# A change to a kernel

A Trainium2 kernel in raw Bass. Each change is traced through the code before it is run; then its result is given, and at the end why.

## The inputs

From the reference program:

~~~python
kernel_name = 'mk_flamingo_gated_d4_seqx_r8_b01a31'
~~~

The reference program's inputs, by name, type and shape:

~~~text
x: float32 [2, 512, 128]
ctx_768: float32 [2, 154, 96]
mask_1x1xSxS2_bk0: bool [1, 1, 512, 154]
g_xattn: float32 [4]
g_ffn: float32 [4]
L0_xattn_Wq: float32 [128, 1024]
L0_xattn_Wk: float32 [96, 1024]
L0_xattn_Wv: float32 [96, 1024]
L0_xattn_Wo: float32 [1024, 128]
L0_xattn_bo: float32 [128]
L0_ffn_weight: float32 [128, 128]
L0_ffn_bias: float32 [128]
L1_xattn_ln_gamma: float32 [128]
L1_xattn_ln_beta: float32 [128]
L1_xattn_Wq: float32 [128, 1024]
L1_xattn_Wkv: float32 [96, 2048]
L1_xattn_Wo: float32 [1024, 128]
L1_xattn_bo: float32 [128]
L1_ffn_sim_matrix: float32 [128, 16]
L1_ffn_gates: float32 [16]
L1_ffn_q_proj: float32 [16, 128, 64]
L1_ffn_k_proj: float32 [16, 128, 64]
L1_ffn_v_proj: float32 [16, 128, 64]
L1_ffn_o_proj: float32 [16, 64, 128]
L2_xattn_Wq: float32 [128, 128]
L2_xattn_Wk: float32 [128, 96]
L2_xattn_Wv: float32 [128, 96]
L2_xattn_Wo: float32 [128, 128]
L2_xattn_bo: float32 [128]
L2_ffn_shared_up: float32 [2, 64, 128]
L2_ffn_shared_down: float32 [2, 128, 64]
L2_ffn_routed_up: float32 [16, 64, 128]
L2_ffn_routed_down: float32 [16, 128, 64]
L2_ffn_router_w: float32 [16, 128]
L3_xattn_w_q: float32 [128, 128]
L3_xattn_b_q: float32 [128]
L3_xattn_w_k: float32 [96, 128]
L3_xattn_b_k: float32 [128]
L3_xattn_w_v: float32 [96, 128]
L3_xattn_b_v: float32 [128]
L3_xattn_w_o: float32 [128, 128]
L3_xattn_b_o: float32 [128]
L3_ffn_W_r: float32 [128, 128]
L3_ffn_W_k: float32 [128, 128]
L3_ffn_W_v: float32 [128, 128]
L3_ffn_mu_r: float32 [128]
L3_ffn_mu_k: float32 [128]
~~~

## The kernel

This version passes the check below. Parts that the changes do not touch are left out, as marked.

~~~python
import numpy as np
import concourse.bass as bass
from concourse import mybir
from concourse.alu_op_type import AluOpType as ALU
F32 = mybir.dt.float32
BF16 = mybir.dt.bfloat16
F16 = mybir.dt.float16
FP8 = mybir.dt.float8e4
U8 = mybir.dt.uint8
ACT = mybir.ActivationFunctionType
AX = mybir.AxisListType
P = 128
B, SEQ, C = 2, 512, 128
TILES = B * SEQ // P
TPB = SEQ // P
KEYS, KPAD = 154, 160
KREM = KPAD - P
CTX = 96
NE = 16
LN_EPS = 1e-5
LOWEST = -1e30
MASKED_ROW = 1e29
HEADS = [16, 16, 4, 16]
DIM = [64, 64, 32, 8]
UNITS = [h // 4 for h in HEADS]
UNIT0 = [TILES * sum(UNITS[:l]) for l in range(4)]
SCALE = [1.0 / float(np.sqrt(np.float32(d))) for d in DIM]
# ... lines 28 to 31 left out
    at = 0
    for name, n in items:
        table[name] = (at, n)
# ... lines 35 to 53 left out
def build(nc, x, w128, w96, rows, mask, cf32, cbf, out):
# ... lines 55 to 60 left out
    X = sb("X", [P, TILES, C])
# ... lines 62 to 68 left out
    tg = sb("tg", [P, 8])
    bo_tg = sb("bo_tg", [P, 4, C])
    half = sb("half", [P, 1])
    G = [sb(f"G{s}", [P, B, 16, KEYS]) for s in range(2)]
    VOM = [sb(f"VOM{s}", [P, B, 16, C]) for s in range(2)]
    VOR = [sb(f"VOR{s}", [P, B, 4, C]) for s in range(2)]
    WOM = sb("WOM", [P, 4 * C])
    V3S = sb("V3S", [P, B, 2, C])
    KT = sb("KT", [P, 2, B, KPAD])
    VT = sb("VT", [P, 3, B, KPAD])
# ... lines 79 to 82 left out
    xn = sb("xn", [P, 2, C])
    st6f = sb("st6f", [P, 2, 6])
    mvf = sb("mvf", [P, 2, 2])
    vef = sb("vef", [P, 2, 1])
    rstdf = sb("rstdf", [P, 2, 1])
    xf = sb("xf", [P, 2, C])
    xT = sb("xT", [P, 2, C])
    qT = sb("qT", [P, 2, C])
# ... lines 91 to 104 left out
    YT = sb("YT", [P, B, 1 + SEQ])
# ... lines 106 to 122 left out
    psum = nc.alloc_psum_tensor("psum", [P, 8, 512], F32)
    bank = [psum[:, i, :] for i in range(8)]
    def w(name, n=None, off=0):
        at, size = W128[name]
        at += GROUP_SHIFT[max(i for i in range(4) if at >= GROUP_AT[i])]
        return w128_sb[:, at + off:at + off + (size if n is None else n)]
    def wc(name, n=None, off=0):
        at, size = W96[name]
        return w96_sb[0:CTX, at + off:at + off + (size if n is None else n)]
    at = W96["wk0"][0]
    ys, PC, PCT, ge = (w96_sb[:, at + i * 2 * SEQ:at + (i + 1) * 2 * SEQ].rearrange("p (s n) -> p s n", s=2) for i in range(4))
    def row(name):
        at, size = ROWS[name]
        return rows_sb[:, at:at + size]
    ident = cf_sb[:, 0:P]
# ... lines 138 to 160 left out
    S = {n: sem(n) for n in names}
    def ln_index(l, t, second=False):
        return [0, 8, 24, 32][l] + (2 * t + second if l == 1 else t)
# ... lines 164 to 167 left out
    def pool_ln(pool, n):
        pool.wait_ge(S["mvs"], n + 1)
        pool.tensor_scalar(ve[:, n % 2, :], mv[:, n % 2, 1:2], LN_EPS, 1.0, ALU.add, ALU.mult).then_inc(S["ves"], 1)
        pool.wait_ge(S["ves"], n + 1)
        pool.tensor_tensor(rstd[:, n % 2, :], ve[:, n % 2, :], half[:, :], ALU.pow).then_inc(S["rstds"], 1)
    def dve_ln_apply(dve, n, src, dst):
        dve.wait_ge(S["rstds"], n + 1)
        dve.tensor_scalar(dst, src, mv[:, n % 2, 0:1], rstd[:, n % 2, :], ALU.subtract, ALU.mult).then_inc(S["lnout"], 1)
    def dve_f_stats(dve, l, t):
        n = TILES * l + t
        if l == 0:
            dve.wait_ge(S["xupd"], 2 + t + 1)
        else:
            dve.wait_ge(S["xupd"], XUPD[l] + t + 3)
        dve.bn_stats(st6f[:, n % 2, :], X[:, t, :]).then_inc(S["fstats"], 1)
        dve.wait_ge(S["fstats"], n + 1)
        dve.bn_aggr(mvf[:, n % 2, :], st6f[:, n % 2, :]).then_inc(S["fmvs"], 1)
    def pool_f_ln(pool, l, t):
        n = TILES * l + t
        pool.wait_ge(S["fmvs"], n + 1)
        pool.tensor_scalar(vef[:, n % 2, :], mvf[:, n % 2, 1:2], LN_EPS, 1.0, ALU.add, ALU.mult).then_inc(S["fves"], 1)
        pool.wait_ge(S["fves"], n + 1)
        pool.tensor_tensor(rstdf[:, n % 2, :], vef[:, n % 2, :], half[:, :], ALU.pow).then_inc(S["frstds"], 1)
# ... lines 191 to 198 left out
        dve.tensor_scalar(xf[:, n % 2, :], X[:, t, :], mvf[:, n % 2, 0:1], rstdf[:, n % 2, :], ALU.subtract, ALU.mult).then_inc(S["flnout"], 1)
    bank6_read = [(S["vom_sb"], 16)]
    def bank6(pe, sem_name, count):
        pe.wait_ge(*bank6_read[0])
        bank6_read[0] = (S[sem_name], count)
# ... lines 204 to 315 left out
    def dve_pre16(dve):
# ... lines 317 to 322 left out
        for n in range(2 * HEAD2):
# ... lines 324 to 327 left out
            for j in range(2):
                last = dve.tensor_copy(VOM[l][:, :, 2 * blk + j, :], bank[4 + 2 * j][:, 0:B * C].rearrange("p (b c) -> p b c", b=B))
# ... lines 330 to 335 left out
    def pe_pre1_kv(pe, l):
# ... lines 337 to 350 left out
        for b in range(B):
            for j in range(4):
                mm = pe.matmul(bank[3][32 * j:32 * j + 32, (2 * b + 1) * C:(2 * b + 2) * C], wc("ctx", KREM, b * KPAD + P), wc("wv3"),
                               start=True, stop=True)
        mm.then_inc(S["kv_psum"], 1)
    def pe_pre1_unit(pe, l, k):
# ... lines 357 to 365 left out
        for j in range(4):
            mm = pe.matmul(bank[3][32 * j:32 * j + 32, 0:C], VT[:, n % 2, b, P:KPAD], WOM[:, j * C:(j + 1) * C], start=True, stop=True)
        mm.then_inc(S["vo_psum"], 1)
    def act_pre1_kv(act, l):
        n = KV0[l]
        act.wait_ge(S["kv_psum"], n + 1)
        bias = w("bk3") if l == 3 else 0.0
        act.activation(KT[:, n % 2, :, :], bank[2][:, 0:B * KPAD].rearrange("p (b k) -> p b k", b=B), ACT.Identity,
                       bias=bias).then_inc(S["kt_sb"], 1)
# ... lines 375 to 390 left out
    def pool_pre1_g2(pool):
        n = KV0[2]
        pool.wait_ge(S["kt_sb"], n + 1)
        for b in range(B):
            last = pool.tensor_tensor(G[0][:, b, 0:4, :], KT[:, n % 2, b, 0:KEYS].unsqueeze(1).to_broadcast([P, 4, KEYS]),
                                      hm2.unsqueeze(2).to_broadcast([P, 4, KEYS]), ALU.mult)
        last.then_inc(S["g_sb"], 1)
    K3 = [G[1][:, b, 0:8, :] for b in range(B)]
# ... lines 399 to 401 left out
    def pool_pre1_3(pool):
# ... lines 403 to 409 left out
        for b in range(B):
            last = pool.tensor_tensor(V3[b], V3S[:, b, 0, :].rearrange("p (r d) -> p r d", r=4).unsqueeze(2).to_broadcast([P, 4, 4, 32]),
# ... lines 412 to 414 left out
        for b in range(B):
            pool.tensor_tensor(K3R[b].rearrange("p (j k) -> p j k", j=4)[:, :, 0:KEYS - P],
                               K3[b][:, 0:4, P:KEYS], K3[b][:, 4:8, P:KEYS], ALU.add)
            last = pool.tensor_tensor(V3R[b], V3S[:, b, 1, :].rearrange("p (r d) -> p r d", r=4),
# ... lines 419 to 426 left out
    def pe_scores(pe, l, t, g):
# ... lines 428 to 437 left out
        for i in range(2):
            dst = sview(u)[i][:, 0:2 * KEYS]
            h = 4 * g + 2 * i
            mm = pe.matmul(dst, lhs, G[l % 2][:, t // TPB, h:h + 2, :], start=True, stop=(l != 1))
            if l == 1:
                mm = pe.matmul(dst, identb, maskb[:, t % TPB, :].unsqueeze(1).to_broadcast([P, 2, KEYS]),
                               start=False, stop=True)
        mm.then_inc(S["scores"], 1)
    def dve_max(dve, l, t, g):
# ... lines 447 to 449 left out
        last = dve.tensor_reduce((nmr if l == 1 else nm)[:, u % 2, :].rearrange("p (i h) -> p i h", i=2),
                                 psum[:, 2 * (u % 2):2 * (u % 2) + 2, 0:2 * KEYS].rearrange("p i (h k) -> p i h k", h=2), AX.X, ALU.max, negate=True)
        if l == 1:
            last.then_inc(S["rawmax"], 1)
            dve.wait_ge(S["rawmax"], u - UNIT0[1] + 1)
            last = dve.tensor_scalar(nm[:, u % 2, :], nmr[:, u % 2, :], MASKED_ROW, None, ALU.min)
        last.then_inc(S["negmax"], 1)
    def act_exp(act, l, t, g, half):
# ... lines 458 to 462 left out
        for j in (2 * half, 2 * half + 1):
            a = act.activation(E[:, u % 2, j, 0:KEYS], sview(u)[j // 2][:, (j % 2) * KEYS:(j % 2 + 1) * KEYS], ACT.Exp,
                               bias=nm[:, u % 2, j:j + 1], accum_out=rs[:, u % 2, j:j + 1])
# ... lines 466 to 505 left out
    def pool_xbias(pool, l, t):
        n = ln_index(l, t)
        pool.wait_ge(S["lnout"], n + 1)
        if l == 0 and t == 0:
            pool.wait_ge(S["botg_ready"], 4)
        pool.tensor_tensor(X[:, t, :], X[:, t, :], bo_tg[:, l, :], ALU.add).then_inc(S["xbias"], 1)
# ... lines 512 to 523 left out
    def dve_a_stats(dve, l, t):
        if xready(l, t):
            dve.wait_ge(S["f0_upd"] if l == 1 else S["xupd"], xready(l, t))
        elif t == 0:
            dve.wait_ge(in_x, 16)
        dve_ln_stats(dve, ln_index(l, t), X[:, t, :])
    def dve_a_apply(dve, l, t):
        n = ln_index(l, t)
        a = TILES * l + t
        dve.wait_ge(S["xt_psum"], a + 1)
        dve_ln_apply(dve, n, X[:, t, :], xn[:, t % 2, :])
        if l == 1:
            dve.wait_ge(S["lnout"], n + 1)
            dve_ln_stats(dve, n + 1, xn[:, t % 2, :])
# ... lines 538 to 593 left out
    bq_s = sb("bq_s", [P, 1])
    table = sb("table", [P, 1])
    def prepare(eng, kind, layers, i):
        per = UNITS[layers[0]]
        for p in ([i % 4] if per == 4 else (3, 2, 1, 0)):
            at, tile = divmod(i // 4 + 1 if per == 4 else i + 5 - p, TILES)
            if 0 <= at < len(layers):
                l = layers[at]
                if kind == "dve":
                    (dve_a_stats, dve_a_apply, dve_a_apply2, nothing)[p](eng, l, tile)
                if kind == "pool" and p == 0:
                    pool_a(eng, l, tile)
                if l == 2 and p == 3 and tile >= 2:
                    continue
                if kind == "pe":
                    ((nothing, nothing, nothing, pe_xT) if l == 1 else (nothing, nothing, pe_xT, pe_q))[p](eng, l, tile)
                if kind == "act":
                    ((nothing, nothing, nothing, act_xT) if l == 1 else (nothing, nothing, act_xT, act_q))[p](eng, l, tile)
# ... lines 612 to 658 left out
        at = GATE[(l, b)]
# ... lines 660 to 751 left out
    def pe_y(pe, l, t):
        k = TILES * (l - 1) + t
        pe.wait_ge(S["flnout"], TILES * l + t + 1)
        bank6(pe, "y_sb", k + 1)
        pe.transpose(bank[6][:, 0:P], xf[:, t % 2, :], ident).then_inc(S["y_psum"], 1)
    def act_y(act, l, t):
        k = TILES * (l - 1) + t
        b, i = divmod(t, TPB)
        act.wait_ge(S["y_psum"], k + 1)
        act.activation(YT[:, b, 1 + i * P:1 + (i + 1) * P], bank[6][:, 0:P], ACT.Copy).then_inc(S["y_sb"], 1)
        if l == 1:
            if k >= 1:
                act.wait_ge(S["sq"], k)
            act.activation(ub[:, 0, :], xf[:, t % 2, :], ACT.Square, accum_out=ss[:, b, i, :]).then_inc(S["sq"], 1)
# ... lines 766 to 768 left out
    def pe_logits(pe, l, b):
# ... lines 770 to 773 left out
        pe.wait_ge(S["y_sb"], TILES * (l - 1) + TPB * (b + 1))
        bank6(pe, "gate", GATE_READ[m])
        for i in range(TPB):
            mm = pe.matmul(bank[6][:, i * NE:(i + 1) * NE], YT[:, b, 1 + i * P:1 + (i + 1) * P], weights, start=True, stop=True)
        mm.then_inc(S["lg_psum"], 1)
    GATE_READ = [1, 14, 28, 34]
    def dve_split(dve, m):
# ... lines 781 to 786 left out
        dve.tensor_tensor(left[:, :, :], src, parts[0], ALU.subtract).then_inc(S["t3_step"], 1)
# ... lines 788 to 790 left out
        dve.tensor_tensor(parts[2], left[:, :, :], parts[1], ALU.subtract).then_inc(S["rw_ready"], 1)
    rwT_psum = bank[6][0:96, 0:SEQ // 2].bitcast(BF16)
    def pe_rwT(pe, m):
        pe.wait_ge(S["rw_ready"], m + 1)
        bank6(pe, "rwt_sb", m + 1)
        for i in range(TPB):
            mm = pe.transpose(rwT_psum[:, i * P:(i + 1) * P], RW3[:, m % 2, i, :], identb)
        mm.then_inc(S["rwt_psum"], 1)
    T3_READ = [0, 0, 2 * NE + 8, 2 * NE + 16]
    def act_rwT(act, m):
# ... lines 801 to 803 left out
        act.activation(T3[:, m % 2, :], rwT_psum, ACT.Copy).then_inc(S["rwt_sb"], 1)
# ... lines 805 to 810 left out
    def gate_links(dve, at):
        step = [at]
        def link(ins):
            step[0] += 1
            ins.then_inc(S["gate"], 1)
            dve.wait_ge(S["gate"], step[0])
        return link
    def dve_gate1a(dve, b, part):
        link = gate_links(dve, 13 * b + (0, 3, 6)[part])
        lg, _, rp, fb, hard = (gt[i][:, :, :] for i in range(5))
# ... lines 821 to 828 left out
        if part == 1:
            for i in range(TPB):
                last = dve.max(m8[:, i, :], gt[0][:, i, :])
            link(last)
            link(dve.tensor_copy(mr[:, :, 0:2], m8[:, :, 0:2]))
            for i in range(TPB):
                last = dve.match_replace(gt[2][:, i, :], mr[:, i, :], gt[0][:, i, :], -3e38)
# ... lines 836 to 842 left out
    def dve_gate1b(dve, b):
# ... lines 844 to 848 left out
        dve.reciprocal(col[2][:, :, :], col[1][:, :, :]).then_inc(S["cr"], 1)
# ... lines 850 to 852 left out
    def act_gate1(act, b):
        act.wait_ge(S["gate"], 13 * b + 3)
        act.activation(gt[1][:, :, :], gt[6][:, :, :], ACT.Exp).then_inc(S["gate_act"], 1)
# ... lines 856 to 881 left out
    def pe_f1_qkv(pe, b):
# ... lines 883 to 885 left out
        for e in range(NE):
# ... lines 887 to 898 left out
            if e % 2:
                if b and e == 1:
                    pe.wait_ge(S["vt1_sb"], b)
                for i in range(2):
                    mm = pe.matmul(bank[5][64 * i:64 * i + 64, :], w("v", 64, 64 * (e - 1 + i)), weighted[(r - 1 + i) % 4],
                                   start=(e == 1), stop=(e == NE - 1))
                mm.then_inc(S["qkv_psum"], 1)
# ... lines 906 to 909 left out
    def dve_f1_qkv(dve, b):
        if b == 0:
            dve.tensor_tensor(stack, ident[:, 0:64], ident[:, 64:128], ALU.add).then_inc(S["stack"], 1)
        for e in range(NE):
# ... lines 914 to 917 left out
            dve.tensor_tensor(weighted[r % 4], YT[:, b, 1:], rbank(r)[:, :], ALU.mult).then_inc(S["ys_ready"], 1)
# ... lines 919 to 928 left out
    def act_f1_qkv(act, b):
# ... lines 930 to 938 left out
        act.activation(q1[:, :], bank[4][0:64, :], ACT.Copy, scale=0.125).then_inc(S["q1_sb"], 1)
        act.activation(vT, bank[5][:, :], ACT.Copy).then_inc(S["vt1_sb"], 1)
    def pe_f1_slot(pe, b, s):
        if s == 0:
# ... lines 943 to 946 left out
            for i in range(TPB):
                mm = pe.matmul(bank[1][:, 64 * i:64 * i + 64], vT[:, i * P:(i + 1) * P], stack, start=True, stop=True)
            mm.then_inc(S["v_psum"], 1)
        if 0 <= s - 3 < TPB:
            pe_f1_turn(pe, b, s - 3)
        if 0 <= s - 2 < TPB:
# ... lines 953 to 957 left out
            for j in range(i + 1):
                mm = pe.matmul(bank[7][:, 0:64], PCT[:, k % 2, j * P:(j + 1) * P], v1[:, j, :], start=(j == 0), stop=(j == i))
            mm.then_inc(S["ca_psum"], 1)
        if 0 <= s - 1 < TPB:
# ... lines 962 to 968 left out
            for j in range(i + 1):
                mm = pe.transpose(bank[1][:, j * P:(j + 1) * P], PC[:, k % 2, j * P:(j + 1) * P], ident)
            mm.then_inc(S["ct_psum"], 1)
# ... lines 972 to 979 left out
    def pe_f1_turn(pe, b, i):
# ... lines 981 to 983 left out
        pe.transpose(bank[6][:, 0:P], adup[:, :, :], ident).then_inc(S["at_psum"], 1)
    def dve_f1_slot(dve, b, s):
# ... lines 986 to 990 left out
        if 0 <= s - 2 < TPB:
# ... lines 992 to 994 left out
            dve.reciprocal(col[2][:, i, :], col[1][:, i, :]).then_inc(S["cr"], 1)
# ... lines 996 to 1001 left out
        if s < TPB:
            k = TPB * b + s
            dve.wait_ge(S["cs"], k + 1)
            dve.tensor_reduce(col[3][:, s, :], bank[0][:, 0:(s + 1) * P], AX.X, ALU.max, negate=True).then_inc(S["cmax"], 1)
    def act_f1_slot(act, b, s):
        if 0 <= s - 3 < TPB:
            i = s - 3
            act.wait_ge(S["at_psum"], TPB * b + i + 1)
            act.activation(aT[b][:, i * P:(i + 1) * P], bank[6][:, 0:P], ACT.Copy).then_inc(S["at_sb"], 1)
        if 0 <= s - 1 < TPB:
# ... lines 1012 to 1016 left out
            act.activation(PCT[:, k % 2, 0:(i + 1) * P], bank[1][:, 0:(i + 1) * P], ACT.Copy).then_inc(S["ct_sb"], 1)
        if s < TPB:
# ... lines 1019 to 1022 left out
            act.activation(PC[:, k % 2, 0:(s + 1) * P], bank[0][:, 0:(s + 1) * P], ACT.Exp, bias=col[3][:, s, :],
# ... lines 1024 to 1053 left out
    def pe_f1_out(pe, o):
        b, e = divmod(o, 8)
# ... lines 1056 to 1064 left out
        for i in range(TPB):
            mm = pe.matmul(bank[5 - b][:, i * C:(i + 1) * C], ys[:, o % 2, i * P:(i + 1) * P], w("o", 128, 128 * e),
                           start=(e == 0 and i == 0), stop=(e == 7), skip_group_check=True)
        mm.then_inc(S["o_psum"], 1)
    def dve_f1_out(dve, o):
        b, e = divmod(o, 8)
# ... lines 1071 to 1078 left out
        dve.tensor_tensor(ys[:, o % 2, :], aT[b], rbank(r)[:, :], ALU.mult).then_inc(S["ys_ready"], 1)
# ... lines 1080 to 1082 left out
    def dve_xupd_batch(dve, b, gate, src=5):
        dve.scalar_tensor_tensor(X[:, TPB * b:TPB * (b + 1), :], bank[src][:, :].rearrange("p (t c) -> p t c", t=TPB),
                                 tg[:, gate:gate + 1], X[:, TPB * b:TPB * (b + 1), :], ALU.mult, ALU.add).then_inc(S["xupd"], 1)
    def dve_gate2a(dve, b):
# ... lines 1087 to 1090 left out
        link(dve.tensor_reduce(col[0][:, :, 0], lgp, AX.X, ALU.max))
        link(dve.tensor_tensor(gt[0][:, :, :], lgp, col[0][:, :, :].to_broadcast([P, TPB, NE]), ALU.subtract))
    def dve_gate2b(dve, b, part):
        m = 2 + b
        link = gate_links(dve, 26 + 6 * b + (2, 4)[part])
        if part == 0:
            dve.wait_ge(S["gate_act"], m + 1)
            link(dve.tensor_reduce(col[1][:, :, 0], gt[1][:, :, :], AX.X, ALU.add))
            dve.reciprocal(col[2][:, :, :], col[1][:, :, :]).then_inc(S["cr"], 1)
            dve.wait_ge(S["cr"], 10 + b + 1)
            link(dve.tensor_tensor(gt[2][:, :, :], gt[1][:, :, :], col[2][:, :, :].to_broadcast([P, TPB, NE]), ALU.mult))
        if part == 1:
            for i in range(TPB):
                last = dve.max(m8[:, i, :], gt[2][:, i, :])
            link(last)
            link(dve.tensor_copy(mr[:, :, 0:4], m8[:, :, 0:4]))
            for i in range(TPB):
                last = dve.match_replace(gt[3][:, i, :], mr[:, i, :], gt[2][:, i, :], 0.0)
            last.then_inc(S["cnorm"], 1)
            dve.wait_ge(S["cnorm"], b + 1)
            dve.tensor_tensor(RW[b][:, :, :], gt[2][:, :, :], gt[3][:, :, :], ALU.subtract).then_inc(S["rw"], 1)
            dve_split(dve, m)
    def act_gate2(act, b):
        act.wait_ge(S["gate"], 26 + 6 * b + 2)
        act.activation(gt[1][:, :, :], gt[0][:, :, :], ACT.Exp).then_inc(S["gate_act"], 1)
    R2 = OUT1 + 16
    NUP = 9
    def a2_tail(eng, kind):
        if kind == "pe":
            pe_y(eng, 2, 3)
# ... lines 1121 to 1123 left out
            pe_y(eng, 2, 4)
            pe_pv(eng, 2, 7, 0)
        if kind == "act":
            act_y(eng, 2, 3)
            act_pt(eng, 2, 7, 0)
            act_gate2(eng, 0)
            act_y(eng, 2, 4)
            eng.activation(table[:, :], half[:, :], ACT.Gelu)
        if kind == "dve":
            dve_xupd(eng, 2, 5)
            dve_f_stats(eng, 2, 5)
# ... lines 1135 to 1139 left out
            dve_f_stats(eng, 2, 6)
            dve_f_apply(eng, 2, 5)
            dve_xupd(eng, 2, 7)
            dve_f_stats(eng, 2, 7)
            dve_f_apply(eng, 2, 6)
        if kind == "pool":
            for t in (5, 6, 7):
                pool_f_ln(eng, 2, t)
    def f2_side(eng, kind, n):
        if n < 3:
            if kind == "pe":
                pe_y(eng, 2, 5 + n)
            if kind == "act":
                act_y(eng, 2, 5 + n)
# ... lines 1154 to 1169 left out
        first3(eng, kind, *divmod(n, NUP))
    NF2 = B * NUP
    up_bank = [bank[0], bank[1], bank[4]]
    up_out = [ge[:, 0, :], ge[:, 1, :], PCT[:, 0, :]]
# ... lines 1174 to 1178 left out
    def pe_f2(pe):
        def up(n):
            b, k = divmod(n, NUP)
            if n >= 3:
                pe.wait_ge(S["gelu_ready"], n - 2)
            if k == 0:
                pe.wait_ge(S["y_sb"], TILES + TPB * (b + 1))
            pe.matmul(up_bank[n % 3][:, :], w("up", 128, 128 * k), YT[:, b, 1:], start=True, stop=True).then_inc(S["up_psum"], 1)
        def down(n):
            b, k = divmod(n, NUP)
            if k == 0:
                pe.wait_ge(S["gelu_ready"], n + 1)
                if b:
                    pe.wait_ge(S["xupd"], XDONE["a2"])
                src = up_out[n % 3]
            else:
                pe.wait_ge(S["ys_ready"], r2(n) + 1)
                src = ys[:, q2(n) % 2, :]
            for i in range(TPB):
                mm = pe.matmul(down_bank[b][:, i * C:(i + 1) * C], src[:, i * P:(i + 1) * P], w("down", 128, 128 * k),
                               start=(k == 0 and i == 0), stop=(k == NUP - 1), skip_group_check=True)
            mm.then_inc(S["o_psum"], 1)
# ... lines 1201 to 1203 left out
        for n in range(NF2):
            if n + 2 < NF2:
                up(n + 2)
            b, k = divmod(n + 1, NUP)
# ... lines 1208 to 1227 left out
    def dve_f2(dve):
        def weigh(n):
# ... lines 1230 to 1234 left out
            dve.tensor_tensor(ys[:, q2(n) % 2, :], up_out[n % 3], rbank(r2(n))[:, :], ALU.mult).then_inc(S["ys_ready"], 1)
# ... lines 1236 to 1242 left out
    nm3 = sb("nm3", [P, 2, 16])
    P3 = VOM[0][:, :, :, :].rearrange("p b h c -> p b (h c)")
    P3R = VOR[0][:, :, :, :].rearrange("p b h c -> p b (h c)")
    nhl = [NR[:, i, :, :].rearrange("p h k -> p (h k)").bitcast(BF16)[:, 0:P] for i in range(2)]
# ... lines 1247 to 1289 stand in the diff
            pe.wait_ge(S["xupd"], BASE3)
        else:
            pe.wait_ge(S["ex3"], 3 * t)
        for j in range(4):
            for r in range(4):
                pe.matmul(bank[2 + r][:, j * P:(j + 1) * P], K3[t // TPB][row4[r], 4 * (r % 2) + j, 0:P], qT[row4[r], t % 2, :], start=True, stop=False)
            for r in range(4):
                mm = pe.matmul(bank[2 + r][:, j * P:(j + 1) * P], selm[row4[r], j * P:(j + 1) * P], mT[t % 2][row4[r], :], start=False, stop=True)
        mm.then_inc(S["st_psum"], 1)
    def pe_sr(pe, t):
        pe.wait_ge(S["ex3"], 3 * t + 2)
        for r in range(4):
            pe.matmul(bank[2 + r][:, 0:P], K3R[t // TPB][row4[r], :], qT[row4[r], t % 2, :], start=True, stop=False)
        for r in range(4):
            mm = pe.matmul(bank[2 + r][:, 0:P], selm[row4[r], 4 * P:5 * P], mT[t % 2][row4[r], :], start=False, stop=True)
        mm.then_inc(S["sr_psum"], 1)
    def act_st(act, t):
        act.wait_ge(S["st_psum"], t + 1)
        if t >= 2:
            act.wait_ge(S["pv3"], 2 * t - 2)
        for i in range(2):
            act.activation(P3[:, t % 2, 8 * i * P:8 * (i + 1) * P], psum[:, 2 + 2 * i:4 + 2 * i, :].rearrange("p b q -> p (b q)"),
                           ACT.Exp).then_inc(S["ex3"], 1)
# ... lines 1313 to 1322 stand in the diff
            for r in range(4):
                lhs = V3[b][:, r, j, :] if part == 0 else colmask[:, 32 * j:32 * j + 32]
                pe.matmul(o[row4[r], :], lhs, P3[:, t % 2, (4 * r + j) * P:(4 * r + j + 1) * P], start=(j == 0), stop=False)
# ... lines 1326 to 1350 stand in the diff
        pool.wait_ge(S["y_sb"], 2 * TILES + t + 1)
        if t >= 2:
            pool.wait_ge(S["f3_rk"], t - 1)
        before, now = YT[:, b, i * P:(i + 1) * P], YT[:, b, 1 + i * P:1 + (i + 1) * P]
        step, part = PC[:, t % 2, 0:C], PC[:, t % 2, C:3 * C].rearrange("p (m q) -> p m q", m=2)
        pool.tensor_tensor(step, now, before, ALU.subtract).then_inc(S["f3_a"], 1)
        pool.wait_ge(S["f3_a"], 2 * t + 1)
        pool.tensor_tensor(part, step.unsqueeze(1).to_broadcast([P, 2, C]), mu2.unsqueeze(2).to_broadcast([P, 2, C]), ALU.mult).then_inc(S["f3_a"], 1)
# ... lines 1359 to 1458 stand in the diff
            def load(i):
                at, to, shift = GROUP_AT[i], GROUP_AT[i + 1], GROUP_SHIFT[i]
                sp.dma_start(w128_sb[:, at + shift:to + shift], w128[:, at:to]).then_inc(in_w[i], 16)
            def load96(i, *spans):
# ... lines 1463 to 1476 left out
            sp.dma_start(X[:, :, :], x.rearrange("b (t p) c -> p (b t) c", p=P)).then_inc(in_x, 16)
# ... lines 1478 to 1483 left out
            for upto in (TPB, TILES - 1, TILES):
                sp.wait_ge(S["f3_upd"], upto)
                sp.dma_start(out.rearrange("b (t p) c -> p (b t) c", p=P)[:, done:upto, :], X[:, done:upto, :]).then_inc(out_done, 16)
# ... lines 1487 to 1489 left out
        def _(pool):
            pool.memset(half[:, :], -0.5)
# ... lines 1492 to 1494 left out
            pool.memset(YT[:, :, 0:1], 0.0)
# ... lines 1496 to 1500 left out
            pool_pre1_3(pool)
            for o in range(8, 16):
                first2(pool, "pool", o)
            attention([2], pool, "pool", -1, 1)
# ... lines 1505 to 1511 stand in the diff
            act.dma_start(cf_sb[:, :], cf32).then_inc(in_c, 16)
            act.dma_start(mask_u8[:, :, :], mask.rearrange("(t p) k -> p t k", p=P)).then_inc(in_mask, 16)
            act.sem_inc(S["exps"], 2)
            act.sem_inc(S["pt_sb"], 2)
            act_pre16(act)
            act.wait_ge(S["setup_pool"], 1)
            attention([0, 1], act, "act", -4, 4)
            for b in range(B):
                act_f1_qkv(act, b)
            f1_second(act, "act")
# ... lines 1522 to 1528 stand in the diff
            dve.sem_inc(S["xupd"], 2)
            dve_pre16(dve)
            dve.wait_ge(S["setup_pool"], 1)
            attention([0, 1], dve, "dve", -2, 4)
            for b in range(B):
                dve_f1_qkv(dve, b)
                if b == 0:
                    dve.wait_ge(in_w[3], 16)
                    dve.tensor_scalar(bq_s[:, :], w("bq3"), SCALE[3], None, ALU.mult)
            f1_second(dve, "dve")
            dve.memset(mr[:, :, :], -1.0)
# ... lines 1540 to 1546 stand in the diff
            pe.sem_inc(S["pv"], 2)
            pe.sem_inc(S["xt_psum"], 2)
            pe_pre16(pe)
            pe.wait_ge(in_c, 32)
            attention([0, 1], pe, "pe", -4, 4)
            for b in range(B):
                pe_f1_qkv(pe, b)
            f1_second(pe, "pe")
# ... lines 1555 to 1561 stand in the diff
    up = np.concatenate([f("L2_ffn_shared_up"), f("L2_ffn_routed_up")]).reshape(18 * 64, C)
    down = np.concatenate([f("L2_ffn_shared_down"), f("L2_ffn_routed_down")]).transpose(0, 2, 1).reshape(18 * 64, C)
    colv = lambda k: f(k).reshape(P, 1)
    parts = {
# ... lines 1566 to 1573 left out
        "wq3": f("L3_xattn_w_q"), "wo3": f("L3_xattn_w_o"),
# ... lines 1575 to 1578 left out
        "wr": f("L3_ffn_W_r").T, "wk": f("L3_ffn_W_k").T, "wv": f("L3_ffn_W_v").T,
# ... lines 1580 to 1582 left out
    ctx[:, :KEYS] = f("ctx_768")
# ... lines 1584 to 1592 left out
def constants():
# ... lines 1594 to 1597 left out
    cf[:, 2 * P:2 * P + 32] = (r[:, None] // 32 == r[None, :32] // 8) & (r[:, None] % 32 < KEYS - P)
# ... lines 1599 to 1605 left out
    at = 2 * P + NE * P
# ... lines 1607 to 1612 left out
    cb[:, at + 4 * P:at + 5 * P] = (head == 4 * (r[:, None] // 32) + r[None, :] // 32) & (r[None, :] % 32 < KEYS - P)
# ... lines 1614 to 1625 left out
~~~

## The check

Each version is built for the chip and then run in the instruction-level simulator with its race detector on. The run must end, and the outputs must be finite and agree with the reference within bounds. A version can fail by a data race, a semaphore race, a deadlock, NaN or inf, wrong values, a read of memory that it has not written, or a refusal by the build. The simulator fills memory that was never written with NaN and refuses most reads of bytes that still belong to an earlier tile.

## Change 1, to the kernel above

~~~diff
--- before.py
+++ after.py
@@ -1247,43 +1247,83 @@
     mT = [NR[:, i, :, :].rearrange("p h k -> p (h k)").bitcast(BF16)[:, P:2 * P] for i in range(2)]
     oT = [PT[:, i, 0, :] for i in range(2)]
     rden = [PT[:, i, 1, :] for i in range(2)]
-    mT_psum = bank[6][:, 0:64].bitcast(BF16)
     row4 = [slice(32 * r, 32 * r + 32) for r in range(4)]
     BASE3 = 2 + XUPD[3]
+    HEADS3 = [slice(0, 3), slice(3, 6), slice(6, 8)]
     def pe_s3(pe, t, g):
         if g == 0:
             pe.wait_ge(S["q_sb"], TILES + t + 1)
         if t == 0 and g == 0:
             pe.wait_ge(S["g_sb"], KV0[4])
-        if 4 * t + g:
-            pe.wait_ge(S["max3"], 4 * t + g)
+        if 3 * t + g:
+            pe.wait_ge(S["max3"], 3 * t + g)
+        if g == 0 and t >= 5:
+            pe.wait_ge(S["f3_u"], t - 4)
+        n = HEADS3[g].stop - HEADS3[g].start
         for i in range(2):
             r = slice(64 * i, 64 * i + 64)
-            mm = pe.matmul(bank[i][:, 0:2 * KEYS], qT[r, t % 2, :], K3[t // TPB][r, 2 * g:2 * g + 2, :], start=True, stop=True)
+            mm = pe.matmul(bank[i][:, 0:n * KEYS], qT[r, t % 2, :], K3[t // TPB][r, HEADS3[g], :], start=True, stop=True)
         mm.then_inc(S["s3"], 1)
     def dve_max3(dve, t, g):
-        dve.wait_ge(S["s3"], 4 * t + g + 1)
-        dst = nm3[:, t % 2, :].rearrange("p (i h) -> p i h", i=2)[:, :, 2 * g:2 * g + 2]
-        dve.tensor_reduce(dst, psum[:, 0:2, 0:2 * KEYS].rearrange("p i (h k) -> p i h k", h=2), AX.X, ALU.max,
+        dve.wait_ge(S["s3"], 3 * t + g + 1)
+        n = HEADS3[g].stop - HEADS3[g].start
+        dst = nm3[:, t % 2, :].rearrange("p (i h) -> p i h", i=2)[:, :, HEADS3[g]]
+        dve.tensor_reduce(dst, psum[:, 0:2, 0:n * KEYS].rearrange("p i (h k) -> p i h k", h=n), AX.X, ALU.max,
                           negate=True).then_inc(S["max3"], 1)
     def dve_nhl(dve, t):
         both = nhl[t % 2].rearrange("p (r s h) -> p r s h", r=4, s=2)
         src = nm3[:, t % 2, :].unsqueeze(1).to_broadcast([P, 4, 16])
-        dve.wait_ge(S["max3"], 4 * t + 4)
+        dve.wait_ge(S["max3"], 3 * t + 3)
         if t >= 2:
             dve.wait_ge(S["mt_psum"], t - 1)
         dve.tensor_copy(both[:, :, 0, :], src).then_inc(S["nh3"], 1)
         dve.wait_ge(S["nh3"], t + 1)
         dve.tensor_tensor(both[:, :, 1, :], src, both[:, :, 0, :], ALU.subtract).then_inc(S["nhl3"], 1)
+    y3_psum, mT_psum = bank[6][:, 0:P], bank[6][:, P:P + 64].bitcast(BF16)
+    rk3_psum, xT3_psum = bank[6][:, 0:2 * P], bank[6][:, 2 * P:3 * P]
+    fv3_psum, q3_psum, wo3_at = bank[0][:, 0:P], bank[6][:, 0:P], bank[7][:, 2 * P:3 * P]
+    def tiles(*ts):
+        return [0 <= t < TILES for t in ts]
+    def end1(i):
+        return (S["mt_psum"], i) if i - 1 < TILES else (S["y_psum"], 2 * TILES + i - 3)
+    def end2(i):
+        return (S["xt_psum"], 2 + 3 * TILES + i + 2) if i + 1 < TILES else (S["f3_rk"], i - 3)
+    def pe_free1(pe, i):
+        pe.wait_ge(S["q_sb"], TILES + min(i + 1, TILES))
+    def pe_free2(pe, i):
+        if i == 0:
+            pe.wait_ge(S["q_sb"], TILES + 1)
+        if 1 <= i <= TILES:
+            pe.wait_ge(S["mt_sb"], i)
+        if i >= 4:
+            pe.wait_ge(S["y_sb"], 2 * TILES + i - 3)
+    def pe_free3(pe, i):
+        if i >= 4:
+            pe.wait_ge(S["f3_relu"], i - 3)
     def pe_mt(pe, t):
         pe.wait_ge(S["nhl3"], t + 1)
-        bank6(pe, "mt_sb", t + 1)
         pe.transpose(mT_psum, nhl[t % 2], identb).then_inc(S["mt_psum"], 1)
     def act_mt(act, t):
         act.wait_ge(S["mt_psum"], t + 1)
         if t >= 2:
             act.wait_ge(S["sr_psum"], t - 1)
         act.activation(mT[t % 2], mT_psum, ACT.Copy).then_inc(S["mt_sb"], 1)
+    def pe_xT3(pe, t):
+        pe.wait_ge(S["lnout"], ln_index(3, t) + 1)
+        pe.transpose(xT3_psum, xn[:, t % 2, :], ident).then_inc(S["xt_psum"], 1)
+    def act_xT3(act, t):
+        act.wait_ge(S["xt_psum"], 3 * TILES + t + 3)
+        if t >= 2:
+            act.wait_ge(S["q_psum"], TILES + t - 1)
+        act.activation(xT[:, t % 2, :], xT3_psum, ACT.Copy).then_inc(S["xt_sb"], 1)
+    def pe_q3(pe, t):
+        pe.wait_ge(S["xt_sb"], 3 * TILES + t + 1)
+        pe.matmul(q3_psum, w("wq3"), xT[:, t % 2, :], start=True, stop=True).then_inc(S["q_psum"], 1)
+    def act_q3(act, t):
+        act.wait_ge(S["q_psum"], TILES + t + 1)
+        if t >= 2:
+            act.wait_ge(S["sr_psum"], t - 1)
+        act.activation(qT[:, t % 2, :], q3_psum, ACT.Identity, bias=bq_s[:, :], scale=SCALE[3]).then_inc(S["q_sb"], 1)
     def pe_st(pe, t):
         pe.wait_ge(S["mt_sb"], t + 1)
         if t == 0:
@@ -1313,10 +1353,16 @@
     def act_sr(act, t):
         act.wait_ge(S["sr_psum"], t + 1)
         act.activation(P3R[:, t % 2, :].rearrange("p (r q) -> p r q", r=4), psum[:, 2:6, 0:P], ACT.Exp).then_inc(S["ex3"], 1)
+    LAST = TILES - 1
     def pe_pv3(pe, t, part):
-        if part == 0:
+        if part == 1:
             pe.wait_ge(S["ex3"], 3 * t + 3)
-            pe.wait_ge(S["xupd"], BASE3 + t)
+            if t == 0:
+                pe.wait_ge(S["xupd"], BASE3)
+            else:
+                pe.wait_ge(S["o3"], t)
+        else:
+            pe.wait_ge(S["xupd"], BASE3 + min(t, LAST - 1))
         o = bank[7][:, part * C:(part + 1) * C]
         b = t // TPB
         for j in range(4):
@@ -1326,25 +1372,44 @@
         for r in range(4):
             mm = pe.matmul(o[row4[r], :], V3R[b][:, r, :] if part == 0 else remmask, P3R[:, t % 2, r * P:(r + 1) * P], start=False, stop=True)
         mm.then_inc(S["pv3"], 1)
+    def dve_rden(dve, t):
+        dve.wait_ge(S["pv3"], 2 * t + 1)
+        dve.reciprocal(rden[t % 2], bank[7][:, C:2 * C]).then_inc(S["rc3"], 1)
     def dve_o3(dve, t):
         dve.wait_ge(S["pv3"], 2 * t + 2)
-        dve.reciprocal(rden[t % 2], bank[7][:, C:2 * C]).then_inc(S["rc3"], 1)
         dve.wait_ge(S["rc3"], t + 1)
         if t >= 2:
             dve.wait_ge(S["wo3_psum"], t - 1)
         dve.tensor_tensor(oT[t % 2], bank[7][:, 0:C], rden[t % 2], ALU.mult).then_inc(S["o3"], 1)
     def pe_wo3(pe, t):
         pe.wait_ge(S["o3"], t + 1)
-        pe.matmul(bank[7][:, 2 * C:3 * C], oT[t % 2], w("wo3"), start=True, stop=True).then_inc(S["wo3_psum"], 1)
+        if t < LAST:
+            pe.wait_ge(S["rc3"], t + 2)
+        pe.matmul(bank[5][:, 0:P] if t == LAST else wo3_at, oT[t % 2], w("wo3"), start=True, stop=True).then_inc(S["wo3_psum"], 1)
     def dve_xupd3(dve, t):
         dve.wait_ge(S["wo3_psum"], t + 1)
         dve.wait_ge(S["xbias"], 3 * TILES + t + 1)
-        dve.scalar_tensor_tensor(X[:, t, :], bank[7][:, 2 * C:3 * C], tg[:, 3:4], X[:, t, :], ALU.mult, ALU.add).then_inc(S["xupd"], 1)
+        dve.scalar_tensor_tensor(X[:, t, :], bank[5][:, 0:P] if t == LAST else wo3_at, tg[:, 3:4], X[:, t, :], ALU.mult, ALU.add).then_inc(S["xupd"], 1)
     def pool_f3_apply(pool, t):
         n = 3 * TILES + t
         pool.wait_ge(S["frstds"], n + 1)
         pool.wait_ge(S["y_psum"], 2 * TILES + t - 1)
         pool.tensor_scalar(xf[:, n % 2, :], X[:, t, :], mvf[:, n % 2, 0:1], rstdf[:, n % 2, :], ALU.subtract, ALU.mult).then_inc(S["flnout"], 1)
+    def dve_f3_apply(dve, t):
+        n = 3 * TILES + t
+        dve.wait_ge(S["frstds"], n + 1)
+        dve.wait_ge(S["y_psum"], 2 * TILES + t - 1)
+        dve.tensor_scalar(xf[:, n % 2, :], X[:, t, :], mvf[:, n % 2, 0:1], rstdf[:, n % 2, :], ALU.subtract, ALU.mult).then_inc(S["flnout"], 1)
+    def pe_y3(pe, t):
+        pe.wait_ge(S["flnout"], 3 * TILES + t + 1)
+        pe.transpose(bank[2][:, 0:P] if t == LAST else y3_psum, xf[:, t % 2, :], ident).then_inc(S["y_psum"], 1)
+    def act_y3(act, t):
+        b, i = divmod(t, TPB)
+        if t >= LAST - 1:
+            act.wait_ge(S["y_psum"], 2 * TILES + t + 1)
+        else:
+            act.wait_ge(*end1(t + 4))
+        act.activation(YT[:, b, 1 + i * P:1 + (i + 1) * P], bank[2][:, 0:P] if t == LAST else y3_psum, ACT.Copy).then_inc(S["y_sb"], 1)
     mu2 = w128_sb[:, W128["muR"][0] + GROUP_SHIFT[3]:W128["muR"][0] + GROUP_SHIFT[3] + 2]
     def pool_f3_mix(pool, t):
         b, i = divmod(t, TPB)
@@ -1359,100 +1424,195 @@
         pool.wait_ge(S["f3_a"], 2 * t + 2)
         pool.tensor_tensor(ys[:, t % 2, 0:2 * C].rearrange("p (m q) -> p m q", m=2), part, before.unsqueeze(1).to_broadcast([P, 2, C]),
                            ALU.add).then_inc(S["f3_b"], 1)
+    def dve_f3_mix(dve, t):
+        b, i = divmod(t, TPB)
+        dve.wait_ge(S["y_sb"], 2 * TILES + t + 1)
+        dve.wait_ge(S["f3_rk"], t - 1)
+        before, now = YT[:, b, i * P:(i + 1) * P], YT[:, b, 1 + i * P:1 + (i + 1) * P]
+        dve.tensor_tensor(PC[:, t % 2, 0:C], now, before, ALU.subtract).then_inc(S["f3_a"], 1)
+        dve.wait_ge(S["f3_a"], 2 * t + 1)
+        for m in range(2):
+            last = dve.scalar_tensor_tensor(ys[:, t % 2, m * C:(m + 1) * C], PC[:, t % 2, 0:C], mu2[:, m:m + 1], before, ALU.mult, ALU.add)
+        last.then_inc(S["f3_b"], 1)
+    def rk_psum(t):
+        return bank[3][:, 0:2 * P] if t == LAST else rk3_psum
     def pe_f3_rk(pe, t):
         pe.wait_ge(S["f3_b"], t + 1)
-        bank6(pe, "f3_relu", t + 1)
-        pe.matmul(bank[6][:, 0:C], w("wk"), ys[:, t % 2, C:2 * C], start=True, stop=True)
-        pe.matmul(bank[6][:, C:2 * C], ys[:, t % 2, 0:C], w("wr"), start=True, stop=True).then_inc(S["f3_rk"], 1)
+        pe.matmul(rk_psum(t)[:, 0:C], w("wk"), ys[:, t % 2, C:2 * C], start=True, stop=True)
+        pe.matmul(rk_psum(t)[:, C:2 * C], ys[:, t % 2, 0:C], w("wr"), start=True, stop=True).then_inc(S["f3_rk"], 1)
     def act_f3(act, t):
-        act.wait_ge(S["f3_rk"], t + 1)
+        if t >= LAST - 1:
+            act.wait_ge(S["f3_rk"], t + 1)
+        else:
+            act.wait_ge(*end2(t + 4))
         if t >= 2:
             act.wait_ge(S["f3_v"], t - 1)
             act.wait_ge(S["f3_u"], t - 1)
-        act.activation(ge[:, t % 2, 0:C], bank[6][:, 0:C], ACT.Relu).then_inc(S["f3_r"], 1)
-        act.activation(PCT[:, t % 2, 0:C], bank[6][:, C:2 * C], ACT.Tanh, scale=0.5).then_inc(S["f3_relu"], 1)
+        act.activation(ge[:, t % 2, 0:C], rk_psum(t)[:, 0:C], ACT.Relu).then_inc(S["f3_r"], 1)
+        act.activation(PCT[:, t % 2, 0:C], rk_psum(t)[:, C:2 * C], ACT.Tanh, scale=0.5).then_inc(S["f3_relu"], 1)
+    def act_f3_square(act, t):
         act.wait_ge(S["f3_r"], t + 1)
         act.activation(ge[:, t % 2, C:2 * C], ge[:, t % 2, 0:C], ACT.Square).then_inc(S["f3_k2"], 1)
     def pe_f3_v(pe, t):
         pe.wait_ge(S["f3_k2"], t + 1)
-        bank6(pe, "f3_u", t + 1)
-        pe.matmul(bank[6][:, 0:C], ge[:, t % 2, C:2 * C], w("wv"), start=True, stop=True).then_inc(S["f3_v"], 1)
+        pe.wait_ge(S["max3"], 3 * min(t + 5, TILES))
+        if t >= 1:
+            pe.wait_ge(S["f3_u"], t)
+        pe.matmul(bank[4][:, 0:P] if t == LAST else fv3_psum, ge[:, t % 2, C:2 * C], w("wv"), start=True, stop=True).then_inc(S["f3_v"], 1)
     def dve_f3_out(dve, t):
         dve.wait_ge(S["f3_v"], t + 1)
-        dve.scalar_tensor_tensor(PCT[:, t % 2, C:2 * C], PCT[:, t % 2, 0:C], 1.0, bank[6][:, 0:C], ALU.add, ALU.mult).then_inc(S["f3_u"], 1)
+        dve.scalar_tensor_tensor(PCT[:, t % 2, C:2 * C], PCT[:, t % 2, 0:C], 1.0, bank[4][:, 0:P] if t == LAST else fv3_psum, ALU.add, ALU.mult).then_inc(S["f3_u"], 1)
         dve.wait_ge(S["f3_u"], t + 1)
         dve.scalar_tensor_tensor(X[:, t, :], PCT[:, t % 2, C:2 * C], tgh[:, :], X[:, t, :], ALU.mult, ALU.add).then_inc(S["f3_upd"], 1)
     def pe_warm(pe, dst, n):
         for i in range(n):
             pe.matmul(dst, identb, cb_sb[:, 0:512], start=True, stop=True)
-    NHL, TURN, REST, PV, DEN, OUT, WO, UPD, FSTAT, FY, FRK, FV, FOUT = 4, 5, 7, 8, 10, 10, 11, 11, 12, 14, 16, 17, 18
-    def attention3(eng, kind):
-        for i in range(4 * (TILES - 1) + FOUT + 1):
-            t, g = divmod(i, 4)
-            def at(step):
-                n, r = divmod(i - step, 4)
-                return n if r == 0 and 0 <= n < TILES else None
-            if kind == "pe":
-                if t < TILES:
-                    pe_s3(eng, t, g)
-                prepare(eng, kind, [3], i)
-                if at(NHL) is not None:
-                    pe_mt(eng, at(NHL))
-                if i < TURN:
-                    pe_warm(eng, bank[4], 3)
-                if at(REST) is not None:
-                    pe_sr(eng, at(REST))
-                if at(TURN) is not None:
-                    pe_st(eng, at(TURN))
-                if at(PV) is not None:
-                    pe_pv3(eng, at(PV), 0)
-                if at(DEN) is not None:
-                    pe_pv3(eng, at(DEN), 1)
-                if at(FY) is not None:
-                    pe_y(eng, 3, at(FY))
-                if at(FRK) is not None:
-                    pe_f3_rk(eng, at(FRK))
-                if at(FV) is not None:
-                    pe_f3_v(eng, at(FV))
-                if at(WO) is not None:
-                    pe_wo3(eng, at(WO))
-                if i > 4 * TILES:
-                    pe_warm(eng, bank[0], 2)
-            if kind == "act":
-                if i == 0:
-                    eng.activation(table[:, :], half[:, :], ACT.Exp)
-                prepare(eng, kind, [3], i)
-                if at(NHL) is not None:
-                    act_mt(eng, at(NHL))
-                if at(REST) is not None:
-                    act_sr(eng, at(REST))
-                if at(TURN) is not None:
-                    act_st(eng, at(TURN))
-                if at(FY) is not None:
-                    act_y(eng, 3, at(FY))
-                if at(FRK) is not None:
-                    act_f3(eng, at(FRK))
-            if kind == "dve":
-                if at(NHL) is not None:
-                    dve_nhl(eng, at(NHL))
-                if at(FSTAT) is not None:
-                    dve_f_stats(eng, 3, at(FSTAT))
-                prepare(eng, kind, [3], i)
-                if at(FOUT) is not None:
-                    dve_f3_out(eng, at(FOUT))
-                if t < TILES:
-                    dve_max3(eng, t, g)
-                if at(OUT) is not None:
-                    dve_o3(eng, at(OUT))
-                if at(UPD) is not None:
-                    dve_xupd3(eng, at(UPD))
-            if kind == "pool":
-                if at(FSTAT) is not None:
-                    pool_f_ln(eng, 3, at(FSTAT))
-                    pool_f3_apply(eng, at(FSTAT))
-                if at(FY) is not None:
-                    pool_f3_mix(eng, at(FY))
-                prepare(eng, kind, [3], i)
+    def pe_attention3(pe):
+        for i in range(TILES + 1):
+            s3, st, pv, wo, y = tiles(i, i - 1, i - 2, i - 3, i - 4)
+            after = i + 1 < TILES
+            if s3:
+                pe_s3(pe, i, 0)
+            if i == 0:
+                pe_warm(pe, bank[4], 4)
+            pe_free1(pe, i)
+            if y:
+                pe_y3(pe, i - 4)
+            if st:
+                pe_mt(pe, i - 1)
+            if pv:
+                pe_pv3(pe, i - 2, 1)
+            if s3:
+                pe_s3(pe, i, 1)
+            if i == 0:
+                pe_warm(pe, bank[4], 4)
+            pe_free2(pe, i)
+            if y:
+                pe_f3_rk(pe, i - 4)
+            if after:
+                pe_xT3(pe, i + 1)
+            if wo:
+                pe_wo3(pe, i - 3)
+            if st:
+                pe_st(pe, i - 1)
+            if s3:
+                pe_s3(pe, i, 2)
+            if i == 0:
+                pe_warm(pe, bank[4], 4)
+            if pv:
+                pe_pv3(pe, i - 2, 0)
+            pe_free3(pe, i)
+            if y:
+                pe_f3_v(pe, i - 4)
+            if after:
+                pe_q3(pe, i + 1)
+            if st:
+                pe_sr(pe, i - 1)
+        i = TILES + 1
+        pe_free1(pe, i)
+        pe_y3(pe, 5)
+        pe_warm(pe, bank[1], 2)
+        pe_pv3(pe, 7, 1)
+        pe_free2(pe, i)
+        pe_f3_rk(pe, 5)
+        pe_wo3(pe, 6)
+        pe_pv3(pe, 7, 0)
+        pe_f3_v(pe, 5)
+        pe_warm(pe, bank[1], 2)
+        pe_free3(pe, i)
+        pe_y3(pe, 6)
+        pe_wo3(pe, 7)
+        pe_warm(pe, bank[1], 5)
+        pe_free2(pe, i + 1)
+        pe_f3_rk(pe, 6)
+        pe_warm(pe, bank[1], 2)
+        pe_y3(pe, 7)
+        pe_warm(pe, bank[1], 2)
+        pe_f3_v(pe, 6)
+        pe_warm(pe, bank[1], 2)
+        pe_f3_rk(pe, 7)
+        pe_warm(pe, bank[1], 2)
+        pe_f3_v(pe, 7)
+    def act_attention3(act):
+        act.activation(table[:, :], half[:, :], ACT.Exp)
+        for i in range(TILES + 2):
+            _, st, _, _, y = tiles(i, i - 1, i - 2, i - 3, i - 4)
+            after = i + 1 < TILES
+            if y:
+                act_y3(act, i - 4)
+            if st:
+                act_mt(act, i - 1)
+            if y:
+                act_f3(act, i - 4)
+            if after:
+                act_xT3(act, i + 1)
+            if y:
+                act_f3_square(act, i - 4)
+            if st:
+                act_st(act, i - 1)
+            if after:
+                act_q3(act, i + 1)
+            if st:
+                act_sr(act, i - 1)
+        act_y3(act, 6)
+        act_f3(act, 6)
+        act_f3_square(act, 6)
+        act_y3(act, 7)
+        act_f3(act, 7)
+        act_f3_square(act, 7)
+    def dve_attention3(dve):
+        dve_a_stats(dve, 3, 1)
+        for i in range(TILES + 1):
+            s3, _, pv, wo, y = tiles(i, i - 1, i - 2, i - 3, i - 4)
+            if s3:
+                dve_max3(dve, i, 0)
+            if i + 1 < TILES:
+                dve_a_apply(dve, 3, i + 1)
+            if pv:
+                dve_rden(dve, i - 2)
+            if s3:
+                dve_max3(dve, i, 1)
+            if wo:
+                dve_xupd3(dve, i - 3)
+                dve_f_stats(dve, 3, i - 3)
+            if i + 2 < TILES:
+                dve_a_stats(dve, 3, i + 2)
+            if s3:
+                dve_max3(dve, i, 2)
+                dve_nhl(dve, i)
+            if pv:
+                dve_o3(dve, i - 2)
+            if y:
+                dve_f3_out(dve, i - 4)
+        dve_rden(dve, 7)
+        dve_xupd3(dve, 6)
+        dve_f_stats(dve, 3, 6)
+        dve_o3(dve, 7)
+        dve_f3_apply(dve, 6)
+        dve_f3_out(dve, 5)
+        dve_xupd3(dve, 7)
+        dve_f_stats(dve, 3, 7)
+        dve_f3_apply(dve, 7)
+        dve_f3_mix(dve, 7)
+        dve_f3_out(dve, 6)
+        dve_f3_out(dve, 7)
+    def pool_attention3(pool):
+        pool_ln(pool, ln_index(3, 1))
+        for i in range(TILES + 1):
+            _, _, _, wo, y = tiles(i, i - 1, i - 2, i - 3, i - 4)
+            if i + 1 < TILES:
+                pool_xbias(pool, 3, i + 1)
+            if y:
+                pool_f3_mix(pool, i - 4)
+            if wo:
+                pool_f_ln(pool, 3, i - 3)
+                pool_f3_apply(pool, i - 3)
+            if i + 2 < TILES:
+                pool_ln(pool, ln_index(3, i + 2))
+        pool_f3_mix(pool, 5)
+        pool_f_ln(pool, 3, 6)
+        pool_f3_mix(pool, 6)
+        pool_f_ln(pool, 3, 7)
     with nc.Block() as block:
         @block.sync
         def _(sp):
@@ -1505,7 +1665,7 @@
             a2_tail(pool, "pool")
             for n in range(NF2):
                 f2_side(pool, "pool", n)
-            attention3(pool, "pool")
+            pool_attention3(pool)
         @block.scalar
         def _(act):
             act.dma_start(rows_sb[:, :], rows.to_broadcast([P, NROWS])).then_inc(in_rows, 16)
@@ -1522,7 +1682,7 @@
             attention([2], act, "act", -1, 1)
             a2_tail(act, "act")
             act_f2(act)
-            attention3(act, "act")
+            act_attention3(act)
         @block.vector
         def _(dve):
             dve.memset(warm[:, :], 0.0).then_inc(S["warm_ready"], 1)
@@ -1540,7 +1700,7 @@
             attention([2], dve, "dve", -1, 1)
             a2_tail(dve, "dve")
             dve_f2(dve)
-            attention3(dve, "dve")
+            dve_attention3(dve)
         @block.tensor
         def _(pe):
             pe.sem_inc(S["pt_psum"], 2)
@@ -1555,7 +1715,7 @@
             attention([2], pe, "pe", -1, 1)
             a2_tail(pe, "pe")
             pe_f2(pe)
-            attention3(pe, "pe")
+            pe_attention3(pe)
 def layout(i):
     f = lambda k: np.asarray(i[k])
     w64 = lambda a: a.reshape(8, 128, a.shape[1]).transpose(1, 0, 2).reshape(128, -1)
~~~

### Trace

1. Hunks in order.
 - `pe_s3`/`dve_max3`: head groups 3, 3, 2 (`HEADS3`), banks 0 and 1, `max3` now 3 per tile, a new `f3_u` wait.
 - New helpers `end1`, `end2`, `pe_free1..3` replace `bank6()`. New views put y, rk and q at bank 6 columns 0.., mT at 128..191, xT at 256..383, fv in bank 0, and wo in bank 7 columns 256..383.
 - New `pe_xT3`, `act_xT3`, `pe_q3`, `act_q3` use `xt_psum`, `xt_sb`, `q_psum`, `q_sb`.
 - `pe_pv3`: part 1 is issued first, waits `ex3` and `o3`; part 0 waits `xupd >= BASE3 + min(t, LAST - 1)`.
 - `dve_rden` is split from `dve_o3`; `pe_wo3`/`dve_xupd3` use bank 5 for tile 7 only.
 - `dve_f3_apply` and `dve_f3_mix` are new; the last tile uses banks 2, 3, 4 for y, rk, v; `act_f3_square` is split off.
 - `attention3` becomes four per-engine schedules with hand-written tails, and the block bodies call them.

2. Score shapes. Three heads give 3 * 154 = 462 fp32, under 512. The last group has 2 heads, 308 columns. `nm3` slices 0:3, 3:6, 6:8 cover 8 heads per half. `pe_s3(t, g)` waits `max3 >= 3t + g`, the read of the previous group: (0,1) waits 1, (4,0) waits 12, (7,2) waits 23. `dve_nhl(7)` waits 24. Counts agree.

3. Is bank 0 shared safely with fv? `pe_f3_v(t)` waits `max3 >= 3 * min(t + 5, TILES)`. In iteration 4, t=0 needs 15, so `dve_max3(4,2)` is over. Its reader raises `f3_u` to 1, and `pe_s3(5,0)` waits `f3_u >= 1`. Iteration 8: v(4) waits 24 and `f3_u >= 4`. Both directions hold.

4. Is bank 6 written while ScalarE reads it? Iteration 4: `pe_free1` waits `q_sb >= 13` (q of tile 4 read), then y(0) and mT(3) are written. `act_y3(0)` waits `end1(4)` = `mt_psum >= 4`, the second write. `pe_free2(4)` waits `mt_sb >= 4`, `y_sb >= 17`, both reads. Then rk(0) and xT(5); `act_f3(0)` waits `end2(4)` = `xt_psum >= 32`, and xT(5) brings 2 + 24 + 6 = 32. `pe_q3(5)` follows `f3_relu >= 1` and waits `xt_sb >= 30`. Each write group is closed against each read group.

5. Edges of bank 6. Iteration 0 waits `q_sb >= 9`; whether q of tile 0 is the last earlier reader lies in lines left out. Iteration 7 has no xT, and `end2(7)` gives `f3_rk >= 4`, correct. Iteration 8 writes y(4), mT(7); `free3(7)` required `f3_relu >= 4`. In the tail, `end1(9)` is `y_psum >= 22`, y(5); `free2(9)` waits `y_sb >= 22`; `free3(9)` waits `f3_relu >= 6` before y(6); `free2(10)` waits `y_sb >= 23` before rk(6). y(7), rk(7), v(7) and wo(7) go to banks 2, 3, 4, 5, whose last read, `act_sr(7)`, is covered by `ex3 >= 24` in `pe_pv3(7,1)`.

6. Deadlock trial at iteration 4. PE wo(1) needs `o3 >= 2` (VectorE iteration 3) and `rc3 >= 3` (`dve_rden(2)`, before `dve_max3(4,1)`), whose input pv(2,1) is already issued. VectorE `dve_xupd3(1)` needs wo(1), which precedes `pe_s3(4,2)`. `act_q3(5)` needs `sr_psum >= 4`, sr(3), which needs `ex3 >= 11` from `act_st(3)`, earlier on ScalarE, and q(5) precedes sr(3) on PE. No circle. Tail: `pool_f3_mix(5)` needs y(5), whose input comes from pool iteration 8; `dve_f3_apply(6)` then gets `frstds` 31. No circle.

7. Do two engines incrementing `flnout` confuse a wait? Pool applies tiles 0..5, VectorE 6 and 7. VectorE's apply(6) needs `pool_f_ln(6)`, which follows mix(5), which needs `y_sb >= 22`, hence y(5), hence `flnout >= 30`. Ordered. For `f3_a`/`f3_b`, `dve_f3_mix(7)` needs `y_sb >= 24`, and y(7) is issued after rk(6) waited `f3_b >= 7`. Ordered.

8. Bank 7 in the steady state, iteration i: pv(i-2,1), wo(i-3), pv(i-2,0). Readers are rden(i-2), xupd3(i-3), o3(i-2), all on VectorE. pv part 1 waits `o3 >= i-2`, so the previous tile's last read is over. wo(i-3) waits `rc3 >= i-1`, rden(i-2). pv part 0 must follow the read of wo(i-3). After `dve_xupd3(n)`, `xupd` is BASE3 + n + 1, as `dve_f_stats` confirms (`XUPD[3] + t + 3`). At i=4: t=2 waits BASE3 + 2, which is xupd3(1), the reader of wo(1). At i=8: t=6 waits BASE3 + 6, xupd3(5), the reader of wo(5). Correct.

9. Bank 7 in the tail. PE issues `pe_wo3(pe, 6)` and directly `pe_pv3(pe, 7, 0)`. For t=6, `t == LAST` is false, so wo goes to `wo3_at`, bank 7 columns 256..383. The next wait is `xupd >= BASE3 + min(7, 6)` = BASE3 + 6, met by xupd3(5). The reader of wo(6), `dve_xupd3(6)`, is what brings BASE3 + 7. Does another wait separate them? pv part 0 has no other wait; `rc3 >= 8` in wo3(6) covers only rden(7); `o3 >= 7` covers o3(6). VectorE runs `dve_rden(7)`, then `dve_xupd3(6)`, which waits `wo3_psum >= 7` and an old `xbias` value. So once wo(6) completes, VectorE reads bank 7 on all 128 partitions while TensorE streams the pv(7,0) matmuls into columns 0..127 of the same bank.

10. Do disjoint columns save it? The Trainium skill's PSUM page states that a TensorE write and a VectorE read in one bank and quadrant collide at different addresses too, and calls for a guard by bank and quadrant. `o[row4[r], :]` touches all four quadrants, so nothing closes the suspicion.

11. Forecast. The certain fault is the unordered pair pv(7,0) write against `dve_xupd3(6)` read in bank 7: the `LAST - 1` clamp asks for one update too few. No deadlock or missing writer was found that comes earlier. The race detector should report a PSUM bank conflict near the end of layer 3.

Verdict before the run: it fails with a data race (chance of passing: 6 in 100).

### Result

The version failed with a data race.

~~~text
PsumBankConflict: PSUM bank conflict (core 0): DVE READ(psum) and the earlier PE WRITE(psum) both use PSUM bank 7, partitions 0-31, and nothing orders them: the earlier instruction is PE instruction #2358 and engine DVE is only synchronized with PE instructions through #2345.
Prior Instruction I-7414 :  PE Matmult out=[dt.float32@psum_set+3584:[[4096, 32], [1, 128]]] in=[dt.float32@VOM0_set+2432:[[4096, 128], [1, 128]], dt.float32@VOM1_set+2144:[[4096, 128], [1, 32]]] start_tensor_calc=False stop_tensor_calc=False tile_size=(128, 32) tile_position=(0, 0) 
Current Instruction I-3912 : DVE TensorScalarPtr wait:S[xbias]>=31 out=[dt.float32@X_set+768:[[1024, 128], [1, 128]]] in=[dt.float32@psum_set+3840:[[4096, 128], [1, 128]], dt.float32@tg_set+3:[[8, 128], [1, 1]], dt.float32@X_set+768:[[1024, 128], [1, 128]]] op0=AluOpType.mult reverse0=False op1=AluOpType.add reverse1=False apply_transpose=False is_tensor_scalar_addr=False is_scalar_tensor_tensor=True is_tensor_tensor_scan=False negate_second_output=False  update:S[xupd]++1
~~~

## Trying a fix

Step 9 found it. The prior Matmult writes `psum_set+3584`, bank 7 column 0: the first row block of `pe_pv3(pe, 7, 0)`. The current DVE read at +3840, column 256, with `X_set+768`, tile 6, is `dve_xupd3(6)`. The `LAST - 1` clamp leaves them unordered.

~~~diff
--- before.py
+++ after.py
@@ -1363,5 +1363,5 @@
                 pe.wait_ge(S["o3"], t)
         else:
-            pe.wait_ge(S["xupd"], BASE3 + min(t, LAST - 1))
+            pe.wait_ge(S["xupd"], BASE3 + t)
         o = bank[7][:, part * C:(part + 1) * C]
         b = t // TPB
~~~

For tile 7 the wait becomes BASE3 + 7, reached only when `dve_xupd3(6)` has read bank 7; tiles 0 to 6 keep their counts. The new risk is a circle, but `dve_xupd3(6)` needs only wo(6), issued before the wait, and `dve_rden(7)`, fed by part 1, also issued before. The next update needs `pe_wo3(pe, 7)`, after this wait, so the count is safe. A hidden fault in left-out lines remains possible. Chance of passing: 92 in 100.

The patched version passed the check.

The run confirms that the awaited update closes the race and shows no second fault; the patched version was not run on a chip. The patch cures the fault and gives up only the overlap of tile 7's part 0 with the read of tile 6's product. The forecast's "needs only wo(6)" and `dve_rden(7)` leaves out the printed wait `xbias` >= 3 * TILES + t + 1, 31 for tile 6, which `pool_xbias` supplies in iteration 5.

## Why change 1 failed

The deciding rule is a PSUM guard by bank and quadrant, from the Trainium skill's PSUM page. Before the change `pe_pv3` opened part 0 with `pe.wait_ge(S["xupd"], BASE3 + t)`, which held both parts back until the previous tile's product had been read. If the two accesses overlap in time on a chip, the page reports an error and wrong read data (not run).

The trace in hindsight. The forecast before the run was right. Step 9 decided it, and step 10 supplied the bank rule. Both hold. Step 5 left one edge to lines left out, the last reader of bank 6 before layer 3; the patched version, with only the clamp altered, settles that doubt for the simulator. It likewise settles steps 6 and 7 there on deadlock and shared semaphores.

To carry over. When a hand-written tail moves only the last tile to another PSUM bank, check the tile before it: its reader in the old bank must still be ordered against the next matmuls that write any quadrant it reads in that bank, even at disjoint columns.
